# A change to a kernel

A Trainium2 kernel in raw Bass. Each change is traced through the code before it is run; then its result is given, and at the end why.

## The inputs

From the reference program:

~~~python
kernel_name = 'mk_dlrm_tower_d1_rec_r8_c8d416'
~~~

The reference program's inputs, by name, type and shape:

~~~text
dense_ctx: float32 [512, 16]
ids: int32 [512, 39]
tbl_0: float32 [1000, 16]
tbl_1: float32 [1250, 16]
tbl_2: float32 [125000, 16]
tbl_3: float32 [1250, 16]
tbl_4: float32 [1000, 16]
tbl_5: float32 [1250, 16]
tbl_6: float32 [1250, 16]
tbl_7: float32 [125000, 16]
tbl_8: float32 [1250, 16]
tbl_9: float32 [125000, 16]
tbl_10: float32 [125000, 16]
tbl_11: float32 [125000, 16]
tbl_12: float32 [12500, 16]
tbl_13: float32 [1000, 16]
tbl_14: float32 [125000, 16]
tbl_15: float32 [125000, 16]
tbl_16: float32 [12500, 16]
tbl_17: float32 [1000, 16]
tbl_18: float32 [1250, 16]
tbl_19: float32 [125000, 16]
tbl_20: float32 [1250, 16]
tbl_21: float32 [125000, 16]
tbl_22: float32 [12500, 16]
tbl_23: float32 [1250, 16]
tbl_24: float32 [12500, 16]
tbl_25: float32 [125000, 16]
tbl_26: float32 [1000, 16]
tbl_27: float32 [1000, 16]
tbl_28: float32 [1250, 16]
tbl_29: float32 [1000, 16]
tbl_30: float32 [1250, 16]
tbl_31: float32 [12500, 16]
tbl_32: float32 [1000, 16]
tbl_33: float32 [1250, 16]
tbl_34: float32 [1000, 16]
tbl_35: float32 [125000, 16]
tbl_36: float32 [1000, 16]
tbl_37: float32 [1000, 16]
tbl_38: float32 [125000, 16]
W_top1: float32 [400, 512]
b_top1: float32 [512]
W_top2: float32 [512, 256]
b_top2: float32 [256]
W_top3: float32 [256, 1]
L0_rec_W0: float32 [128, 1521]
L0_rec_b0: float32 [128]
L0_rec_W1: float32 [128, 4992]
L0_rec_b1: float32 [128]
L0_rec_W2: float32 [128, 4992]
L0_rec_b2: float32 [128]
~~~

## The kernel

This version passes the check below. Parts that the changes do not touch are left out, as marked.

~~~python
from contextlib import ExitStack
import concourse.bass as bass
from concourse import mybir
ALU = mybir.AluOpType
ACT = mybir.ActivationFunctionType
AX_X = mybir.AxisListType.X
AX_XY = mybir.AxisListType.XY
F32 = mybir.dt.float32
F32R = mybir.dt.float32r
I32 = mybir.dt.int32
P = 128
B = 512
F = 39
D = 16
H = 128
TB = P // D
TILES = B // TB
QT = 4
QB = QT * TB
QN = QT * P
QUADS = TILES // QT
SHIFTS = (F + 1) // 2
SPC = 3
CHUNKS = -(-SHIFTS // SPC)
REP = SPC * F
XROWS = REP + CHUNKS - 1
FPG = P // QB
GATHERS = -(-F // FPG)
DG = 4
DI = D // DG
SIZES = [4, 4, 4, 4, 4, 4, 4, 4, 3, 4]
FIRST = [sum(SIZES[:g]) for g in range(len(SIZES))]
GROUPS = len(SIZES)
YBANKS = 5
KIND = "AADAADAADA"
DVE_GROUPS = [g for g in range(GROUPS) if KIND[g] == "D"]
ACT_GROUPS = [g for g in range(GROUPS) if KIND[g] == "A"]
DVE_STEPS = sum(SIZES[g] for g in DVE_GROUPS)
DVE_DONE = {g: sum(SIZES[x] for x in DVE_GROUPS if x <= g) for g in DVE_GROUPS}
ACT_STEPS = len(ACT_GROUPS)
SLOT = [4, 0, 6, 2, 8, 11, 13]
ADDED = [(0, 1), (2, 3)]
EARLY = slice(4, 10)
EARLY_FIRST = slice(0, 10)
LATE = [slice(10, 16), slice(11, 17)]
ACCS = [10, 16]
BIASED = 15
PAIRS = 17
REDUCTIONS = 2
MULTIPLIED_IN = {(0, 0): [2], (0, 1): [3], (1, 0): [4], (1, 1): [5], (2, 0): [6]}
MULTIPLIED_AHEAD = {(3, 1): [0, 1]}
GATHERED_IN = {(0, 1): range(0, 2), (1, 1): range(2, 4), (2, 1): range(4, 8), (3, 0): range(8, 9),
               (3, 1): range(9, GATHERS)}
REPEATED_IN = (1, 1)
TURNED_AFTER, KEPT_AFTER = (2, 4), (2, 6)
THIRD_TURNED_AFTER, THIRD_KEPT_AFTER = (2, 9), (3, 0)
SUMMED_AFTER = {(0, 2): 0, (0, 5): 1, (0, 8): 2, (1, 1): 3, (1, 8): 4, (2, 8): 5, (3, 2): 6}
SECOND_SUMMED_AFTER = {(1, 9): 0, (2, 1): 1, (2, 3): 2, (2, 5): 3, (2, 7): 4, (3, 0): 5, (3, 2): 6}
FIRST_SUMMED_AFTER = {2: [0], 3: [1], 4: [2], 5: [3], 6: [4], 7: [5, 6]}
SECOND_REGROUPED_AFTER, SECOND_TURNED_AFTER, SECOND_KEPT_AFTER = 3, 7, 7
SUM_D_AFTER = 6
MLP_AFTER = {(0, 3): (0, 0), (1, 3): (1, 0), (2, 3): (0, 1), (3, 3): (1, 1)}
TURNS = ([("w2", g) for g in range(GROUPS)] + [("w1", g) for g in range(4)] + [("w0", 0), ("w0", 1)]
         + [("w1", g) for g in range(4, GROUPS)] + [("dense", 0)])
SPLIT_TURNS = [n for n, (what, g) in enumerate(TURNS) if what == "w1"]
W0_PARTS = 3
W2_PARTS = GROUPS // 2
SYM = F + CHUNKS - 1
def wait(engine, semaphore, value):
    if value > 0:
        engine.wait_ge(semaphore, value)
def gather_rows(g):
    return QB * min(FPG, F - FPG * g)
def laid_through(q):
    return 16 * FPG * DG * (q - 1)
def chunk_rows(c):
    return F * sum(c + CHUNKS * a < SHIFTS for a in range(SPC))
def build(nc, dense_ctx, ids, bases, table, W_top1, b_top1, W_top2, b_top2, W_top3, W0, b0, W1, b1, W2, b2, out):
    K1 = W_top1.shape[0]
    M1 = W_top1.shape[1]
    M2 = W_top2.shape[1]
    C = dense_ctx.shape[1]
    MC1, MC2 = M1 // P, M2 // P
    w2t_dram = nc.dram_tensor("w2t_dram", (P, F * H), F32, kind="Internal").ap()
    with ExitStack() as ctx:
        def sb(name, shape, dt=F32):
            return ctx.enter_context(nc.sbuf_tensor(name, shape, dt))
        def sem(name):
            return ctx.enter_context(nc.semaphore(name))
        ps_y = ctx.enter_context(nc.psum_tensor("ps_y", [P, YBANKS, 512], F32))
        ps_x1 = ctx.enter_context(nc.psum_tensor("ps_x1", [P, 512], F32))
        ps_tr = ctx.enter_context(nc.psum_tensor("ps_tr", [P, 512], F32))
        ps_g = ctx.enter_context(nc.psum_tensor("ps_g", [P, 512], F32))
        ps_h1 = [ps_tr[:], ps_x1[:], ps_y[:, 0, :], ps_y[:, 1, :]]
        ps_r3 = ps_y[:, 2, :]
        ps_h2 = [ps_y[:, 3, :], ps_y[:, 4, :]]
        ps_out = ps_g[0:1, :]
        w1_hi = sb("w1_hi", [P, F * H], F32R)
        w1_lo = sb("w1_lo", [P, F * H], F32R)
        w0t = sb("w0t", [P, CHUNKS, H])
        g_all = sb("g_all", [P, F + 1, B])
        room = sb("room", [P, (CHUNKS + 3) * QN])
        bz = room[:, 0:CHUNKS * QN].rearrange("p (c n) -> p c n", n=QN)
        xa = room[:, CHUNKS * QN:(CHUNKS + 1) * QN]
        x0 = room[:, (CHUNKS + 1) * QN:(CHUNKS + 3) * QN].rearrange("p (a n) -> p a n", n=QN)
        w2t = room[:, 0:F * H]
        ids_all = sb("ids_all", [P, QUADS * GATHERS], I32)
        base = sb("base", [P, GATHERS], I32)
        index = sb("index", [P, 2, GATHERS], I32)
# ... lines 110 to 112 left out
        ident = sb("ident", [P, P])
        mask = sb("mask", [P, TB])
        x1_hi = sb("x1_hi", [P, 2, QN], F32R)
        x1_lo = sb("x1_lo", [P, 2, QN], F32R)
        xt = sb("xt", [P, 2, QT, F])
        bd = sb("bd", [P, 2, QT, F + 1, TB])
        prod = sb("prod", [P, PAIRS, H, 2])
        x2 = sb("x2", [P, 2, H])
        r1 = sb("r1", [P, B])
        dense_t = sb("dense_t", [C, B])
        wt2 = sb("wt2", [P, MC1, M2])
# ... lines 124 to 126 left out
        b02_sum = columns[:, 2:4]
        bt1 = columns[:, 4:4 + MC1]
        bt2 = columns[:, 4 + MC1:4 + MC1 + MC2]
        wt3 = columns[:, 4 + MC1 + MC2:]
        r3 = w0t[:].rearrange("p c h -> p (c h)")[:, 0:B]
        flat_prod = prod[:].rearrange("p n h l -> p (n h l)")
        y_row = flat_prod[:, 0:B]
        w0_sym = flat_prod[:, 0:CHUNKS * REP]
        wt1 = emb_room[:].rearrange("p (c m) -> p c m", m=M1)
        flat_g = g_all[:].rearrange("p j b -> p (j b)")
        w1_in = flat_g[:, 0:F * H]
        w2_in = flat_g[:, F * H:2 * F * H]
        w2_out = flat_g[:, 2 * F * H:3 * F * H]
        w0_in = flat_g[:, 3 * F * H + B:3 * F * H + B + F * F]
        dense_at = 3 * F * H + B + F * F
        dense_in = flat_g[:, dense_at:dense_at + B // P * C].rearrange("p (c d) -> p c d", d=C)
# ... lines 143 to 145 left out
        h1 = g_all
        h2 = g_all[:, MC1:MC1 + MC2, :]
# ... lines 148 to 150 left out
        w1_ld = [sem(f"w1_ld_{g}") for g in range(GROUPS)]
        w2_ld = [sem(f"w2_ld_{n}") for n in range(W2_PARTS)]
# ... lines 153 to 164 left out
        prep_tr, prep_act, prep_dve = sem("prep_tr"), sem("prep_act"), sem("prep_dve")
        w2_saved = sem("w2_saved")
        laid_out = sem("laid_out")
        emb_made = sem("emb_made")
        emb_turned, x0_made = sem("emb_turned"), sem("x0_made")
# ... lines 170 to 173 left out
        z_made, z_used = sem("z_made"), sem("z_used")
        x1_hi_made, x1_lo_made = sem("x1_hi_made"), sem("x1_lo_made")
        xt_turned, xt_made, bd_made = sem("xt_turned"), sem("xt_made"), sem("bd_made")
        y_made = sem("y_made")
        dve_step, act_step, pool_step = sem("dve_step"), sem("act_step"), sem("pool_step")
        reduced = sem("reduced")
        g_summed, g_kept = sem("g_summed"), sem("g_kept")
        late_w2, late_mlp = sem("late_w2"), sem("late_mlp")
        r1_made = sem("r1_made")
        r1_done, r3_summed, r3_made = sem("r1_done"), sem("r3_summed"), sem("r3_made")
        h1_summed, h1_made = sem("h1_summed"), sem("h1_made")
        h2_summed, h2_made = sem("h2_summed"), sem("h2_made")
        y_summed, y_out, stored = sem("y_summed"), sem("y_out"), sem("stored")
        block = ctx.enter_context(nc.Block())
        def share_rest(queue, a):
            at = -CHUNKS * a % F
            queue.dma_start(xa[F * a:F * (a + 1), P:], x0[at:at + F, 0, P:]).then_inc(first_shared, 16)
        def cut_rest(queue, c):
            n = chunk_rows(c)
            queue.dma_start(bz[0:n, c, P:], x0[c:c + n, 0, P:]).then_inc(first_window[c], 16)
# ... lines 194 to 200 left out
        def _(sp):
            def lay_out(q):
                wait(sp, gathered[q % 2], 16 * GATHERS * (q // 2 + 1))
                wait(sp, emb_turned, q)
                for f in range(FPG):
                    n = len(range(f, F, FPG))
                    src = rows[QB * f:QB * (f + 1), q % 2, 0:n, :]
                    for e in range(DG):
                        sp.dma_start(packed[QB * e:QB * (e + 1), f:F:FPG, :],
                                     src[:, :, DI * e:DI * (e + 1)]).then_inc(laid_out, 16)
            def share_rows(q, landed):
                wait(sp, z_made, CHUNKS * q)
                for a in range(SPC):
                    at = -CHUNKS * a % F
                    sp.dma_start(xa[F * a:F * (a + 1), :], x0[at:at + F, q % 2, :]).then_inc(landed, 16)
            def cut_window(q, c, landed):
                wait(sp, z_used, CHUNKS * (q - 1) + c + 1)
                n = chunk_rows(c)
                sp.dma_start(bz[0:n, c, :], x0[c:c + n, q % 2, :]).then_inc(landed, 16)
            sp.dma_start(ids_all[:], ids).then_inc(ids_ld, 16)
            sp.dma_start(dense_in, dense_ctx.rearrange("(c p) d -> p c d", p=P)).then_inc(dense_ld, 16)
            for dst, src in ((b0_col[:], b0), (b2_col[:], b2)):
                sp.dma_start(dst, src.rearrange("(c p) -> p c", p=P),
                             allow_slow_non_contiguous=True).then_inc(small_ld, 16)
            sp.dma_start(b1_row[:], b1.rearrange("(a h) -> a h", a=1).broadcast_to([P, H])).then_inc(small_ld, 16)
            for n in range(W2_PARTS):
                cols = slice(FIRST[2 * n] * H, (FIRST[2 * n + 1] + SIZES[2 * n + 1]) * H)
                sp.dma_start(w2_in[:, cols], W2[:, cols]).then_inc(w2_ld[n], 16)
            for g in range(GROUPS):
                cols = slice(FIRST[g] * H, (FIRST[g] + SIZES[g]) * H)
                sp.dma_start(w1_in[:, cols], W1[:, cols]).then_inc(w1_ld[g], 16)
            sp.wait_ge(x0_made, 1)
            for a in range(SPC):
                share_rest(sp, a)
            for c in range(1, CHUNKS, 2):
                cut_rest(sp, c)
            sp.wait_ge(prep_act, len(TURNS))
            sp.dma_start(w2t_dram, w2_out).then_inc(w2_saved, 16)
            for q in range(1, QUADS):
                sp.wait_ge(x0_made, q + 1)
                share_rows(q, shared[q % 2])
                for c in range(1, CHUNKS):
                    cut_window(q, c, cut[q % 2])
                if q + 1 < QUADS:
                    lay_out(q + 1)
                if q == 2:
                    for dst, src in ((bt1[:], b_top1), (bt2[:], b_top2)):
                        sp.dma_start(dst, src.rearrange("(c p) -> p c", p=P),
                                     allow_slow_non_contiguous=True).then_inc(late_mlp, 16)
                    sp.dma_start(wt3[:], W_top3.rearrange("(c p) a -> p (c a)", p=P),
                                 allow_slow_non_contiguous=True).then_inc(late_mlp, 16)
            sp.wait_ge(emb_turned, QUADS)
            sp.dma_start(wt1[:, 0:K1 // P, :],
                         W_top1[0:K1 // P * P, :].rearrange("(c p) m -> p c m", p=P)).then_inc(late_mlp, 16)
            sp.dma_start(wt1[0:C, K1 // P, :], W_top1[K1 // P * P:K1, :]).then_inc(late_mlp, 16)
            sp.dma_start(wt2[:], W_top2.rearrange("(c p) m -> p c m", p=P)).then_inc(late_mlp, 16)
            sp.wait_ge(w2_saved, 16)
            sp.wait_ge(z_used, CHUNKS * QUADS)
            sp.wait_ge(xt_turned, QUADS)
            sp.dma_start(w2t, w2t_dram).then_inc(late_w2, 16)
            sp.wait_ge(y_out, 1)
            sp.dma_start(out.rearrange("b a -> a b"), y_row[0:1, :]).then_inc(stored, 16)
            sp.wait_ge(stored, 16)
        @block.gpsimd
        def _(pool):
            def make_index(q):
                wait(pool, laid_out, laid_through(q - 2) if q > 3 else 0)
                if q == 2:
                    pool.wait_ge(regrouped_dve, 1)
                    pool.wait_ge(regrouped_act, 1)
                if q == 3:
                    pool.wait_ge(regrouped_pool, 1)
                    pool.wait_ge(regrouped_act, 2)
                nc.gpsimd.tensor_tensor(index[:, q % 2, :], ids_all[:, q * GATHERS:(q + 1) * GATHERS], base[:],
                                        ALU.add).then_inc(index_made, 1)
                wait(pool, index_made, q + 1)
# ... lines 277 to 353 left out
        def _(act):
# ... lines 355 to 359 left out
            def keep_x0(q):
                wait(act, z_made, CHUNKS * (q - 1))
                wait(act, emb_turned, q + 1)
                dst = x0[0:XROWS, q % 2, :].rearrange("p (t d b) -> p d t b", d=D, b=TB)
                src = ps_tr[0:XROWS].rearrange("p (d t b) -> p d t b", d=D, b=TB)
                nc.scalar.copy(dst, src).then_inc(x0_made, 1)
# ... lines 366 to 370 left out
            def keep_x1(q):
                wait(act, y_made, GROUPS * QT * (q - 1))
                wait(act, z_used, CHUNKS * (q + 1))
                nc.scalar.activation(x1_hi[:, q % 2, :], ps_x1[:], ACT.Identity,
                                     bias=b0_col[:, 0:1]).then_inc(x1_hi_made, 1)
            def keep_turn(n):
                act.wait_ge(prep_tr, n + 1)
                bank = ps_y[:, n % YBANKS, :]
                what, g = TURNS[n]
                if what in ("w1", "w2"):
                    cols = slice(FIRST[g] * H, (FIRST[g] + SIZES[g]) * H)
                    dst, src = (w1_hi if what == "w1" else w2_out)[:, cols], bank[:, 0:SIZES[g] * H]
                elif what == "w0":
                    c = 4 * g
                    full = [x for x in range(c, min(c + 4, CHUNKS)) if chunk_rows(x) == REP]
# ... lines 386 to 421 left out
            def scale(T, g):
                k = ACT_GROUPS.index(g)
                q, ti = T // QT, T % QT
                wait(act, reduced, REDUCTIONS * (T - 1) + (1 if k < 5 else 2))
                wait(act, y_made, GROUPS * T + g + 1)
                for m in range(SIZES[g]):
                    ins = nc.scalar.activation(prod[:, SLOT[k] + m // 2, :, m % 2], ps_y[:, g % YBANKS, m * H:(m + 1) * H],
                                               ACT.Copy, scale=xt[:, q % 2, ti, FIRST[g] + m:FIRST[g] + m + 1])
                ins.then_inc(act_step, 1)
            def keep_g(T):
                if T == 0:
                    act.wait_ge(w2_saved, 16)
                wait(act, g_summed, T + 1)
                src = ps_g[:, 0:(F + 1) * TB].rearrange("p (j b) -> p j b", b=TB)
                nc.scalar.copy(g_all[:, :, T * TB:(T + 1) * TB], src).then_inc(g_kept, 1)
            for T in range(TILES):
                q, ti = T // QT, T % QT
                if ti == 0:
                    act.wait_ge(xt_made, q + 1)
                for g in ACT_GROUPS:
                    scale(T, g)
# ... lines 443 to 456 left out
                        keep_x0(q + 2)
                    if g == 7 and T > 0:
                        keep_g(T - 1)
            keep_g(TILES - 1)
            act.wait_ge(bsum_made, 1)
            act.wait_ge(r3_summed, 1)
            nc.scalar.activation(r3, ps_r3, ACT.Identity, bias=b02_sum[:, 1:2]).then_inc(r3_made, 1)
            for m in range(MC1):
                act.wait_ge(h1_summed, m + 1)
                nc.scalar.activation(h1[:, m, :], ps_h1[m], ACT.Relu, bias=bt1[:, m:m + 1]).then_inc(h1_made, 1)
            for m in range(MC2):
                act.wait_ge(h2_summed, m + 1)
                nc.scalar.activation(h2[:, m, :], ps_h2[m], ACT.Relu, bias=bt2[:, m:m + 1]).then_inc(h2_made, 1)
            act.wait_ge(y_summed, 1)
            nc.scalar.copy(y_row[0:1, :], ps_out).then_inc(y_out, 1)
        @block.vector
        def _(dve):
            dve.wait_ge(ident_made, 1)
# ... lines 475 to 497 left out
            def sym_rows(at, chunks, n):
                src = sym[:, at:at + 1]
                return bass.AP(src.tensor, src.offset, [list(src.ap[0]), [F, chunks], [F + 1, n]])
# ... lines 501 to 506 left out
            def spread(q):
                wait(dve, g_summed, QT * (q - 1))
                wait(dve, xt_made, q + 1)
                src = ps_tr[:, 0:QT * (F + 1)].rearrange("p (t j) -> p t j", t=QT)[:, :, 0:F]
                nc.vector.tensor_tensor(bd[:, q % 2, :, 0:F, :],
                                        src[:, :, :, None].broadcast_to([P, QT, F, TB]),
                                        mask[:, None, None, :].broadcast_to([P, QT, F, TB]),
                                        ALU.mult).then_inc(bd_made, 1)
# ... lines 515 to 519 left out
            def sum_x1(q):
                nc.vector.tensor_reduce(r1[:, QB * q:QB * (q + 1)].rearrange("p (t b) -> p t b", b=TB),
                                        ps_x1[:].rearrange("p (t d b) -> p t b d", d=D, b=TB), AX_X,
                                        ALU.add).then_inc(r1_made, 1)
            for n in SPLIT_TURNS:
                what, g = TURNS[n]
                dve.wait_ge(prep_act, n + 1)
                cols = slice(FIRST[g] * H, (FIRST[g] + SIZES[g]) * H)
                nc.vector.tensor_tensor(w1_lo[:, cols], ps_y[:, n % YBANKS, 0:SIZES[g] * H], w1_hi[:, cols],
                                        ALU.subtract).then_inc(prep_dve, 1)
            dve.wait_ge(gathered[0], 16 * GATHERS)
            for f in range(FPG // 2):
# ... lines 532 to 565 left out
            def scale_and_sum(T, g):
                q, ti = T // QT, T % QT
                dve.wait_ge(y_made, GROUPS * T + g + 1)
                for m in range(SIZES[g]):
                    done = DVE_DONE[g] - SIZES[g] + m
                    a = prod[:, ACCS[T % 2], :, done % 2]
                    y = ps_y[:, g % YBANKS, m * H:(m + 1) * H]
                    x = xt[:, q % 2, ti, FIRST[g] + m:FIRST[g] + m + 1]
                    wait(dve, dve_step, DVE_STEPS * T + done - 1)
                    if done < 2:
                        ins = nc.vector.tensor_scalar(a, y, x, None, ALU.mult)
                    else:
                        ins = nc.vector.scalar_tensor_tensor(out=a, in0=y, scalar=x, in1=a, op0=ALU.mult, op1=ALU.add)
                    ins.then_inc(dve_step, 1)
# ... lines 580 to 585 left out
            def reduce_late(T):
                dve.wait_ge(act_step, ACT_STEPS * (T + 1))
                dve.wait_ge(dve_step, DVE_STEPS * (T + 1))
                dve.wait_ge(reduced, REDUCTIONS * T + 1)
                wait(dve, g_summed, T - 1)
                nc.vector.tensor_reduce(x2[:, T % 2, :], prod[:, LATE[T % 2]].rearrange("p n h l -> p h n l"), AX_XY,
                                        ALU.add).then_inc(reduced, 1)
# ... lines 593 to 595 left out
            for T in range(TILES):
# ... lines 597 to 617 left out
                scale_and_sum(T, DVE_GROUPS[2])
                if ti == 1 and q + 1 < QUADS:
                    spread(q + 1)
                if T == TILES - QT:
                    dve.wait_ge(bsum_made, 1)
                    dve.wait_ge(r1_made, QUADS)
                    nc.vector.tensor_scalar(r1[:], r1[:], b02_sum[:, 0:1], None, ALU.add).then_inc(r1_done, 1)
            reduce_late(TILES - 1)
        @block.tensor
        def _(pe):
            def turn_rows(q):
                pe.wait_ge(emb_made, q + 1)
                wait(pe, bd_made, q)
                for d in range(DI):
                    ins = nc.tensor.transpose(ps_tr[0:XROWS, d * P:(d + 1) * P], packed[:, :, d], ident[:])
                ins.then_inc(emb_turned, 1)
            def turn_x(q):
                pe.wait_ge(x0_made, q + 1)
                for t in range(QT):
                    ins = nc.tensor.transpose(ps_tr[:, t * (F + 1):t * (F + 1) + F],
                                              x0[0:F, q % 2, t * P:(t + 1) * P], ident[0:F, 0:F])
                ins.then_inc(xt_turned, 1)
            def layer0(q, c):
                r = chunk_rows(c)
                if c == 0:
                    wait(pe, x1_lo_made, q)
                    wait(pe, r1_made, q)
                pe.wait_ge(z_made, CHUNKS * q + c + 1)
                nc.tensor.matmul(ps_x1[:], w0t[0:r, c, :], bz[0:r, c, :], start=c == 0,
                                 stop=c == CHUNKS - 1).then_inc(z_used, 1)
            def turn_prep(n):
                if n >= YBANKS:
                    pe.wait_ge(prep_act, n - YBANKS + 1)
                    if n - YBANKS in SPLIT_TURNS:
                        pe.wait_ge(prep_dve, SPLIT_TURNS.index(n - YBANKS) + 1)
                bank = ps_y[:, n % YBANKS, :]
                what, g = TURNS[n]
                if what in ("w1", "w2"):
                    pe.wait_ge(w1_ld[g] if what == "w1" else w2_ld[g // 2], 16)
                if what in ("w1", "w2"):
                    src = w1_in if what == "w1" else w2_in
                    for m in range(SIZES[g]):
                        j = FIRST[g] + m
                        ins = nc.tensor.transpose(bank[:, m * H:(m + 1) * H], src[:, j * H:(j + 1) * H], ident[:])
                elif what == "w0":
                    pe.wait_ge(w0_summed, 1)
                    for c in range(4 * g, min(4 * g + 4, CHUNKS)):
# ... lines 665 to 702 left out
            def layer1(T, g):
                h, ti = T // QT % 2, T % QT
                n = slice(ti * P, (ti + 1) * P)
                before, t = (g - YBANKS, T) if g >= YBANKS else (g + YBANKS, T - 1)
                if KIND[before] == "D":
                    wait(pe, dve_step, DVE_STEPS * t + DVE_DONE[before])
                else:
                    wait(pe, act_step, ACT_STEPS * t + ACT_GROUPS.index(before) + 1)
                cols = slice(FIRST[g] * H, (FIRST[g] + SIZES[g]) * H)
                y = ps_y[:, g % YBANKS, 0:SIZES[g] * H]
                hi, lo = x1_hi[:, h, n], x1_lo[:, h, n]
                nc.tensor.matmul(y, hi, w1_hi[:, cols], start=True, stop=False)
                nc.tensor.matmul(y, hi, w1_lo[:, cols], start=False, stop=False)
                nc.tensor.matmul(y, lo, w1_hi[:, cols], start=False, stop=True).then_inc(y_made, 1)
            def known_mlp1(m, part):
                if (m, part) == (0, 0):
                    pe.wait_ge(late_mlp, 16 * 6)
                    pe.wait_ge(bd_made, QUADS)
                    pe.wait_ge(x1_lo_made, QUADS)
                    pe.wait_ge(r1_made, QUADS)
                if (m, part) == (0, 1):
                    pe.wait_ge(r1_done, 1)
                w, z = (wt1[0:C, 3, m * P:(m + 1) * P], dense_t[:]) if part == 0 else (wt1[:, 0, m * P:(m + 1) * P], r1[:])
                nc.tensor.matmul(ps_h1[m], w, z, start=part == 0, stop=False)
            def sum_d(T):
                pe.wait_ge(reduced, REDUCTIONS * (T + 1))
                pe.wait_ge(bd_made, T // QT + 1)
                wait(pe, g_kept, T)
                nc.tensor.matmul(ps_g[:, 0:(F + 1) * TB], x2[:, T % 2, :],
                                 bd[:, T // QT % 2, T % QT].rearrange("p j b -> p (j b)"),
                                 start=True, stop=True).then_inc(g_summed, 1)
            for T in range(TILES):
# ... lines 735 to 738 left out
                elif T == 1 or ti == 0:
                    pe.wait_ge(x1_lo_made, q + 1)
                for g in range(GROUPS):
                    layer1(T, g)
                    if nxt and (ti, g) == (1, 4):
                        turn_x(q + 1)
                    if g == SUM_D_AFTER and T > 0:
                        sum_d(T - 1)
                    if T == 0:
                        for c in FIRST_SUMMED_AFTER.get(g, ()):
# ... lines 749 to 753 left out
                    order = SUMMED_AFTER if q > 0 else SECOND_SUMMED_AFTER
                    if nxt and (ti, g) in order:
                        layer0(q + 1, order[ti, g])
                    if not nxt and (ti, g) in MLP_AFTER:
                        known_mlp1(*MLP_AFTER[ti, g])
            for m in range(2, MC1):
                if m == 2:
                    pe.wait_ge(dve_step, DVE_STEPS * (TILES - 1) + DVE_DONE[YBANKS])
                else:
                    pe.wait_ge(act_step, ACT_STEPS * (TILES - 1) + ACT_GROUPS.index(YBANKS + 1) + 1)
                for part in range(2):
                    known_mlp1(m, part)
            sum_d(TILES - 1)
            pe.wait_ge(late_w2, 16)
            pe.wait_ge(g_kept, TILES)
            pe.wait_ge(act_step, ACT_STEPS * TILES)
            for j in range(F):
                ins = nc.tensor.matmul(ps_r3, w2t[:, j * H:(j + 1) * H], g_all[:, j, :], start=j == 0, stop=j == F - 1)
            ins.then_inc(r3_summed, 1)
            for m in range(MC1):
                nc.tensor.matmul(ps_h1[m], wt1[:, 1, m * P:(m + 1) * P], g_all[:, F, :], start=False, stop=False)
            pe.wait_ge(r3_made, 1)
            for m in range(MC1):
                nc.tensor.matmul(ps_h1[m], wt1[:, 2, m * P:(m + 1) * P], r3, start=False,
                                 stop=True).then_inc(h1_summed, 1)
            for half in (range(MC1 - 1), range(MC1 - 1, MC1)):
                for m in range(MC2):
                    for c in half:
                        if m == 0:
                            pe.wait_ge(h1_made, c + 1)
                        ins = nc.tensor.matmul(ps_h2[m], wt2[:, c, m * P:(m + 1) * P], h1[:, c, :],
                                               start=c == 0, stop=c == MC1 - 1)
                    if MC1 - 1 in half:
                        ins.then_inc(h2_summed, 1)
            for m in range(MC2):
                pe.wait_ge(h2_made, m + 1)
                ins = nc.tensor.matmul(ps_out, wt3[:, m:m + 1], h2[:, m, :], start=m == 0, stop=m == MC2 - 1)
            ins.then_inc(y_summed, 1)
_TABLES = [f"tbl_{f}" for f in range(F)]
_REST = ["W_top1", "b_top1", "W_top2", "b_top2", "W_top3", "L0_rec_W0", "L0_rec_b0", "L0_rec_W1", "L0_rec_b1",
         "L0_rec_W2", "L0_rec_b2"]
def kernel(**inputs):
# ... lines 796 to 811 left out
    for name, a in laid_out.items():
        a = _np.ascontiguousarray(a)
        arrays[f"in_{name}"] = a
        aps[name] = nc.dram_tensor(f"in_{name}", a.shape, _mybir.dt.from_np(a.dtype), kind="ExternalInput").ap()
    out = nc.dram_tensor("out_y", (B, 1), F32, kind="ExternalOutput").ap()
# ... lines 817 to 820 left out
~~~

## The check

Each version is built for the chip and then run in the instruction-level simulator with its race detector on. The run must end, and the outputs must be finite and agree with the reference within bounds. A version can fail by a data race, a semaphore race, a deadlock, NaN or inf, wrong values, a read of memory that it has not written, or a refusal by the build. The simulator fills memory that was never written with NaN and refuses most reads of bytes that still belong to an earlier tile.

## Change 1, to the kernel above

~~~diff
--- before.py
+++ after.py
@@ -59,12 +59,22 @@
 FIRST_SUMMED_AFTER = {2: [0], 3: [1], 4: [2], 5: [3], 6: [4], 7: [5, 6]}
 SECOND_REGROUPED_AFTER, SECOND_TURNED_AFTER, SECOND_KEPT_AFTER = 3, 7, 7
 SUM_D_AFTER = 6
-MLP_AFTER = {(0, 3): (0, 0), (1, 3): (1, 0), (2, 3): (0, 1), (3, 3): (1, 1)}
-TURNS = ([("w2", g) for g in range(GROUPS)] + [("w1", g) for g in range(4)] + [("w0", 0), ("w0", 1)]
-         + [("w1", g) for g in range(4, GROUPS)] + [("dense", 0)])
+TURNS = ([("w1", g) for g in range(4)] + [("w0", 0), ("w0", 1)] + [("w1", g) for g in range(4, GROUPS)]
+         + [("dense", 0)])
+PREP_BANKS = YBANKS + 2
 SPLIT_TURNS = [n for n, (what, g) in enumerate(TURNS) if what == "w1"]
 W0_PARTS = 3
-W2_PARTS = GROUPS // 2
+W2_SIZE = 4
+W2_GROUPS = -(-F // W2_SIZE)
+W2_PARTS = W2_GROUPS // 2
+W2_TURNED_IN = {QT * (n // 2 + 1 + n % 2) + (0 if n % 2 else 3): n for n in range(W2_GROUPS)}
+W2_TURNED_AFTER = 4
+W2_SAVED_BEHIND = 4
+HALF = B // 2
+PAIR = 2
+STEPS = -(-F // PAIR)
+RING = 4
+H1_AFTER, H2_AFTER, OUT_AFTER = STEPS + 3, STEPS + 8, STEPS + 13
 SYM = F + CHUNKS - 1
 def wait(engine, semaphore, value):
     if value > 0:
@@ -81,7 +91,8 @@
     M2 = W_top2.shape[1]
     C = dense_ctx.shape[1]
     MC1, MC2 = M1 // P, M2 // P
-    w2t_dram = nc.dram_tensor("w2t_dram", (P, F * H), F32, kind="Internal").ap()
+    w2_dram = [nc.dram_tensor(f"w2_{what}_dram", (P, W2_GROUPS * W2_SIZE * H), F32, kind="Internal").ap()
+               for what in ("hi", "lo")]
     with ExitStack() as ctx:
         def sb(name, shape, dt=F32):
             return ctx.enter_context(nc.sbuf_tensor(name, shape, dt))
@@ -92,9 +103,11 @@
         ps_tr = ctx.enter_context(nc.psum_tensor("ps_tr", [P, 512], F32))
         ps_g = ctx.enter_context(nc.psum_tensor("ps_g", [P, 512], F32))
         ps_h1 = [ps_tr[:], ps_x1[:], ps_y[:, 0, :], ps_y[:, 1, :]]
-        ps_r3 = ps_y[:, 2, :]
-        ps_h2 = [ps_y[:, 3, :], ps_y[:, 4, :]]
+        ps_r3 = [ps_y[:, 2, 0:HALF], ps_y[:, 4, 0:HALF]]
+        ps_h2 = [[ps_y[:, 3, 0:HALF], ps_y[:, 3, HALF:]], [ps_y[:, 2, 0:HALF], ps_y[:, 3, 0:HALF]]]
         ps_out = ps_g[0:1, :]
+        def prep_bank(n):
+            return (ps_y[:, n % PREP_BANKS, :] if n % PREP_BANKS < YBANKS else (ps_x1, ps_g)[n % PREP_BANKS - YBANKS])
         w1_hi = sb("w1_hi", [P, F * H], F32R)
         w1_lo = sb("w1_lo", [P, F * H], F32R)
         w0t = sb("w0t", [P, CHUNKS, H])
@@ -103,7 +116,7 @@
         bz = room[:, 0:CHUNKS * QN].rearrange("p (c n) -> p c n", n=QN)
         xa = room[:, CHUNKS * QN:(CHUNKS + 1) * QN]
         x0 = room[:, (CHUNKS + 1) * QN:(CHUNKS + 3) * QN].rearrange("p (a n) -> p a n", n=QN)
-        w2t = room[:, 0:F * H]
+        w2_hi, w2_lo = w1_hi, w1_lo
         ids_all = sb("ids_all", [P, QUADS * GATHERS], I32)
         base = sb("base", [P, GATHERS], I32)
         index = sb("index", [P, 2, GATHERS], I32)
@@ -114,6 +127,8 @@
         mask = sb("mask", [P, TB])
         x1_hi = sb("x1_hi", [P, 2, QN], F32R)
         x1_lo = sb("x1_lo", [P, 2, QN], F32R)
+        g_hi = sb("g_hi", [P, RING, PAIR * HALF], F32R)
+        g_lo = [x[:, par, :] for par in range(2) for x in (x1_hi, x1_lo)]
         xt = sb("xt", [P, 2, QT, F])
         bd = sb("bd", [P, 2, QT, F + 1, TB])
         prod = sb("prod", [P, PAIRS, H, 2])
@@ -135,8 +150,10 @@
         wt1 = emb_room[:].rearrange("p (c m) -> p c m", m=M1)
         flat_g = g_all[:].rearrange("p j b -> p (j b)")
         w1_in = flat_g[:, 0:F * H]
-        w2_in = flat_g[:, F * H:2 * F * H]
-        w2_out = flat_g[:, 2 * F * H:3 * F * H]
+        w2_rows = W2_SIZE * H // HALF
+        def w2_home(low, g, n=1):
+            at = (0 if low else W2_GROUPS * w2_rows) + w2_rows * g
+            return g_all[:, at:at + w2_rows * n, HALF:]
         w0_in = flat_g[:, 3 * F * H + B:3 * F * H + B + F * F]
         dense_at = 3 * F * H + B + F * F
         dense_in = flat_g[:, dense_at:dense_at + B // P * C].rearrange("p (c d) -> p c d", d=C)
@@ -178,9 +195,12 @@
         dve_step, act_step, pool_step = sem("dve_step"), sem("act_step"), sem("pool_step")
         reduced = sem("reduced")
         g_summed, g_kept = sem("g_summed"), sem("g_kept")
-        late_w2, late_mlp = sem("late_w2"), sem("late_mlp")
+        w2_turned, w2_hi_made, w2_lo_made = sem("w2_turned"), sem("w2_hi_made"), sem("w2_lo_made")
+        late_mlp = sem("late_mlp")
+        late_w2 = [sem(f"late_w2_{n}") for n in range(GROUPS // 2)]
+        g_hi_made, g_lo_made, g_used = sem("g_hi_made"), sem("g_lo_made"), sem("g_used")
         r1_made = sem("r1_made")
-        r1_done, r3_summed, r3_made = sem("r1_done"), sem("r3_summed"), sem("r3_made")
+        r1_done, r3_made = sem("r1_done"), sem("r3_made")
         h1_summed, h1_made = sem("h1_summed"), sem("h1_made")
         h2_summed, h2_made = sem("h2_summed"), sem("h2_made")
         y_summed, y_out, stored = sem("y_summed"), sem("y_out"), sem("stored")
@@ -223,9 +243,6 @@
                 sp.dma_start(dst, src.rearrange("(c p) -> p c", p=P),
                              allow_slow_non_contiguous=True).then_inc(small_ld, 16)
             sp.dma_start(b1_row[:], b1.rearrange("(a h) -> a h", a=1).broadcast_to([P, H])).then_inc(small_ld, 16)
-            for n in range(W2_PARTS):
-                cols = slice(FIRST[2 * n] * H, (FIRST[2 * n + 1] + SIZES[2 * n + 1]) * H)
-                sp.dma_start(w2_in[:, cols], W2[:, cols]).then_inc(w2_ld[n], 16)
             for g in range(GROUPS):
                 cols = slice(FIRST[g] * H, (FIRST[g] + SIZES[g]) * H)
                 sp.dma_start(w1_in[:, cols], W1[:, cols]).then_inc(w1_ld[g], 16)
@@ -234,8 +251,22 @@
                 share_rest(sp, a)
             for c in range(1, CHUNKS, 2):
                 cut_rest(sp, c)
-            sp.wait_ge(prep_act, len(TURNS))
-            sp.dma_start(w2t_dram, w2_out).then_inc(w2_saved, 16)
+            def load_w2(n):
+                cols = 2 * W2_SIZE * H
+                have = min(F * H - cols * n, cols)
+                full = have // HALF
+                dst = w2_home(True, 2 * n, 2)
+                sp.dma_start(dst[:, 0:full, :],
+                             W2[:, cols * n:cols * n + full * HALF].rearrange("p (r c) -> p r c", c=HALF)).then_inc(w2_ld[n], 16)
+                if have > full * HALF:
+                    sp.dma_start(dst[:, full, 0:have - full * HALF],
+                                 W2[:, cols * n + full * HALF:cols * n + have]).then_inc(w2_ld[n], 16)
+            def save_w2(n):
+                sp.wait_ge(w2_lo_made, 2 * n + 2)
+                cols = slice(2 * W2_SIZE * H * n, 2 * W2_SIZE * H * (n + 1))
+                for low in range(2):
+                    sp.dma_start(w2_dram[low][:, cols].rearrange("p (r c) -> p r c", c=HALF),
+                                 w2_home(low, 2 * n, 2)).then_inc(w2_saved, 16)
             for q in range(1, QUADS):
                 sp.wait_ge(x0_made, q + 1)
                 share_rows(q, shared[q % 2])
@@ -243,6 +274,12 @@
                     cut_window(q, c, cut[q % 2])
                 if q + 1 < QUADS:
                     lay_out(q + 1)
+                if q <= W2_PARTS:
+                    if q == 1:
+                        sp.wait_ge(prep_tr, len(TURNS))
+                    load_w2(q - 1)
+                if 0 <= q - W2_SAVED_BEHIND < W2_PARTS:
+                    save_w2(q - W2_SAVED_BEHIND)
                 if q == 2:
                     for dst, src in ((bt1[:], b_top1), (bt2[:], b_top2)):
                         sp.dma_start(dst, src.rearrange("(c p) -> p c", p=P),
@@ -254,13 +291,17 @@
                          W_top1[0:K1 // P * P, :].rearrange("(c p) m -> p c m", p=P)).then_inc(late_mlp, 16)
             sp.dma_start(wt1[0:C, K1 // P, :], W_top1[K1 // P * P:K1, :]).then_inc(late_mlp, 16)
             sp.dma_start(wt2[:], W_top2.rearrange("(c p) m -> p c m", p=P)).then_inc(late_mlp, 16)
-            sp.wait_ge(w2_saved, 16)
-            sp.wait_ge(z_used, CHUNKS * QUADS)
-            sp.wait_ge(xt_turned, QUADS)
-            sp.dma_start(w2t, w2t_dram).then_inc(late_w2, 16)
-            sp.wait_ge(y_out, 1)
-            sp.dma_start(out.rearrange("b a -> a b"), y_row[0:1, :]).then_inc(stored, 16)
-            sp.wait_ge(stored, 16)
+            sp.wait_ge(w2_saved, 32 * W2_PARTS)
+            for n in range(GROUPS // 2):
+                sp.wait_ge(y_made, GROUPS * (TILES - 1) + 2 * n + 2)
+                cols = slice(FIRST[2 * n] * H, (FIRST[2 * n + 1] + SIZES[2 * n + 1]) * H)
+                for low, dst in enumerate((w2_hi, w2_lo)):
+                    sp.dma_start(dst[:, cols].bitcast(F32), w2_dram[low][:, cols]).then_inc(late_w2[n], 16)
+            for half in range(2):
+                n = slice(HALF * half, HALF * (half + 1))
+                sp.wait_ge(y_out, half + 1)
+                sp.dma_start(out.rearrange("b a -> a b")[:, n], y_row[0:1, n]).then_inc(stored, 16)
+            sp.wait_ge(stored, 32)
         @block.gpsimd
         def _(pool):
             def make_index(q):
@@ -375,11 +416,11 @@
                                      bias=b0_col[:, 0:1]).then_inc(x1_hi_made, 1)
             def keep_turn(n):
                 act.wait_ge(prep_tr, n + 1)
-                bank = ps_y[:, n % YBANKS, :]
+                bank = prep_bank(n)
                 what, g = TURNS[n]
-                if what in ("w1", "w2"):
+                if what == "w1":
                     cols = slice(FIRST[g] * H, (FIRST[g] + SIZES[g]) * H)
-                    dst, src = (w1_hi if what == "w1" else w2_out)[:, cols], bank[:, 0:SIZES[g] * H]
+                    dst, src = w1_hi[:, cols], bank[:, 0:SIZES[g] * H]
                 elif what == "w0":
                     c = 4 * g
                     full = [x for x in range(c, min(c + 4, CHUNKS)) if chunk_rows(x) == REP]
@@ -429,8 +470,8 @@
                                                ACT.Copy, scale=xt[:, q % 2, ti, FIRST[g] + m:FIRST[g] + m + 1])
                 ins.then_inc(act_step, 1)
             def keep_g(T):
-                if T == 0:
-                    act.wait_ge(w2_saved, 16)
+                if T == TILES // 2:
+                    act.wait_ge(w2_saved, 32 * W2_PARTS)
                 wait(act, g_summed, T + 1)
                 src = ps_g[:, 0:(F + 1) * TB].rearrange("p (j b) -> p j b", b=TB)
                 nc.scalar.copy(g_all[:, :, T * TB:(T + 1) * TB], src).then_inc(g_kept, 1)
@@ -457,18 +498,52 @@
                         keep_x0(q + 2)
                     if g == 7 and T > 0:
                         keep_g(T - 1)
-            keep_g(TILES - 1)
+                    if g == 6 and T in W2_TURNED_IN:
+                        n = W2_TURNED_IN[T]
+                        act.wait_ge(w2_turned, n + 1)
+                        nc.scalar.copy(w2_home(False, n).bitcast(F32R),
+                                       ps_tr[:].rearrange("p (r c) -> p r c", c=HALF)).then_inc(w2_hi_made, 1)
+            def high_part(u):
+                half, first = u // STEPS, u % STEPS * PAIR
+                n = min(PAIR, F - first)
+                wait(act, g_used, u - RING + 1)
+                nc.scalar.copy(g_hi[:, u % RING, 0:n * HALF].rearrange("p (j b) -> p j b", b=HALF),
+                               g_all[:, first:first + n, HALF * half:HALF * (half + 1)]).then_inc(g_hi_made, 1)
+            def keep_r3(half):
+                n = slice(HALF * half, HALF * (half + 1))
+                act.wait_ge(g_used, STEPS * (half + 1))
+                nc.scalar.activation(r3[:, n], ps_r3[half], ACT.Identity, bias=b02_sum[:, 1:2]).then_inc(r3_made, 1)
+            def keep_h1(half):
+                n = slice(HALF * half, HALF * (half + 1))
+                for m in range(MC1):
+                    act.wait_ge(h1_summed, MC1 * half + m + 1)
+                    nc.scalar.activation(h1[:, m, n], ps_h1[m][:, n], ACT.Relu, bias=bt1[:, m:m + 1]).then_inc(h1_made, 1)
+            def keep_h2(half):
+                n = slice(HALF * half, HALF * (half + 1))
+                for m in range(MC2):
+                    act.wait_ge(h2_summed, MC2 if half == 0 else MC2 + m + 1)
+                    nc.scalar.activation(h2[:, m, n], ps_h2[half][m], ACT.Relu, bias=bt2[:, m:m + 1]).then_inc(h2_made, 1)
+            def keep_y(half):
+                n = slice(HALF * half, HALF * (half + 1))
+                act.wait_ge(y_summed, half + 1)
+                nc.scalar.copy(y_row[0:1, n], ps_out[:, n]).then_inc(y_out, 1)
             act.wait_ge(bsum_made, 1)
-            act.wait_ge(r3_summed, 1)
-            nc.scalar.activation(r3, ps_r3, ACT.Identity, bias=b02_sum[:, 1:2]).then_inc(r3_made, 1)
-            for m in range(MC1):
-                act.wait_ge(h1_summed, m + 1)
-                nc.scalar.activation(h1[:, m, :], ps_h1[m], ACT.Relu, bias=bt1[:, m:m + 1]).then_inc(h1_made, 1)
-            for m in range(MC2):
-                act.wait_ge(h2_summed, m + 1)
-                nc.scalar.activation(h2[:, m, :], ps_h2[m], ACT.Relu, bias=bt2[:, m:m + 1]).then_inc(h2_made, 1)
-            act.wait_ge(y_summed, 1)
-            nc.scalar.copy(y_row[0:1, :], ps_out).then_inc(y_out, 1)
+            for u in range(2 * STEPS):
+                if u == RING:
+                    keep_g(TILES - 1)
+                if u == H1_AFTER + 1:
+                    keep_r3(0)
+                high_part(u)
+                if u == H1_AFTER + RING:
+                    keep_h1(0)
+                if u == H2_AFTER + RING:
+                    keep_h2(0)
+                if u == OUT_AFTER + RING:
+                    keep_y(0)
+            keep_r3(1)
+            keep_h1(1)
+            keep_h2(1)
+            keep_y(1)
         @block.vector
         def _(dve):
             dve.wait_ge(ident_made, 1)
@@ -525,7 +600,7 @@
                 what, g = TURNS[n]
                 dve.wait_ge(prep_act, n + 1)
                 cols = slice(FIRST[g] * H, (FIRST[g] + SIZES[g]) * H)
-                nc.vector.tensor_tensor(w1_lo[:, cols], ps_y[:, n % YBANKS, 0:SIZES[g] * H], w1_hi[:, cols],
+                nc.vector.tensor_tensor(w1_lo[:, cols], prep_bank(n)[:, 0:SIZES[g] * H], w1_hi[:, cols],
                                         ALU.subtract).then_inc(prep_dve, 1)
             dve.wait_ge(gathered[0], 16 * GATHERS)
             for f in range(FPG // 2):
@@ -618,11 +693,27 @@
                 scale_and_sum(T, DVE_GROUPS[2])
                 if ti == 1 and q + 1 < QUADS:
                     spread(q + 1)
+                if T in W2_TURNED_IN:
+                    n = W2_TURNED_IN[T]
+                    dve.wait_ge(w2_hi_made, n + 1)
+                    nc.vector.tensor_tensor(w2_home(True, n).bitcast(F32R),
+                                            ps_tr[:].rearrange("p (r c) -> p r c", c=HALF),
+                                            w2_home(False, n), ALU.subtract).then_inc(w2_lo_made, 1)
                 if T == TILES - QT:
                     dve.wait_ge(bsum_made, 1)
                     dve.wait_ge(r1_made, QUADS)
                     nc.vector.tensor_scalar(r1[:], r1[:], b02_sum[:, 0:1], None, ALU.add).then_inc(r1_done, 1)
             reduce_late(TILES - 1)
+            for u in range(2 * STEPS):
+                half, first = u // STEPS, u % STEPS * PAIR
+                n = min(PAIR, F - first)
+                if u < RING:
+                    dve.wait_ge(y_made, GROUPS * (TILES - (QT if u < 2 else 0)))
+                dve.wait_ge(g_hi_made, u + 1)
+                nc.vector.tensor_tensor(g_lo[u % RING][:, 0:n * HALF].rearrange("p (j b) -> p j b", b=HALF),
+                                        g_all[:, first:first + n, HALF * half:HALF * (half + 1)],
+                                        g_hi[:, u % RING, 0:n * HALF].bitcast(F32).rearrange("p (j b) -> p j b", b=HALF),
+                                        ALU.subtract).then_inc(g_lo_made, 1)
         @block.tensor
         def _(pe):
             def turn_rows(q):
@@ -633,10 +724,22 @@
                 ins.then_inc(emb_turned, 1)
             def turn_x(q):
                 pe.wait_ge(x0_made, q + 1)
+                wait(pe, w2_lo_made, sum(T <= QT * (q - 1) for T in W2_TURNED_IN))
                 for t in range(QT):
                     ins = nc.tensor.transpose(ps_tr[:, t * (F + 1):t * (F + 1) + F],
                                               x0[0:F, q % 2, t * P:(t + 1) * P], ident[0:F, 0:F])
                 ins.then_inc(xt_turned, 1)
+            def turn_w2(T):
+                n = W2_TURNED_IN[T]
+                if n % 2 == 0:
+                    pe.wait_ge(w2_ld[n // 2], 16 if n // 2 < W2_PARTS - 1 else 32)
+                pe.wait_ge(x0_made, T // QT + 3 if n % 2 == 0 else T // QT + 2)
+                wait(pe, w2_lo_made, n)
+                src = w2_home(True, n)
+                for m in range(min(W2_SIZE, F - W2_SIZE * n)):
+                    ins = nc.tensor.transpose(ps_tr[:, m * H:(m + 1) * H],
+                                              src[:, m // 2, m % 2 * H:(m % 2 + 1) * H], ident[:])
+                ins.then_inc(w2_turned, 1)
             def layer0(q, c):
                 r = chunk_rows(c)
                 if c == 0:
@@ -646,19 +749,17 @@
                 nc.tensor.matmul(ps_x1[:], w0t[0:r, c, :], bz[0:r, c, :], start=c == 0,
                                  stop=c == CHUNKS - 1).then_inc(z_used, 1)
             def turn_prep(n):
-                if n >= YBANKS:
-                    pe.wait_ge(prep_act, n - YBANKS + 1)
-                    if n - YBANKS in SPLIT_TURNS:
-                        pe.wait_ge(prep_dve, SPLIT_TURNS.index(n - YBANKS) + 1)
-                bank = ps_y[:, n % YBANKS, :]
+                if n >= PREP_BANKS:
+                    pe.wait_ge(prep_act, n - PREP_BANKS + 1)
+                    if n - PREP_BANKS in SPLIT_TURNS:
+                        pe.wait_ge(prep_dve, SPLIT_TURNS.index(n - PREP_BANKS) + 1)
+                bank = prep_bank(n)
                 what, g = TURNS[n]
-                if what in ("w1", "w2"):
-                    pe.wait_ge(w1_ld[g] if what == "w1" else w2_ld[g // 2], 16)
-                if what in ("w1", "w2"):
-                    src = w1_in if what == "w1" else w2_in
+                if what == "w1":
+                    pe.wait_ge(w1_ld[g], 16)
                     for m in range(SIZES[g]):
                         j = FIRST[g] + m
-                        ins = nc.tensor.transpose(bank[:, m * H:(m + 1) * H], src[:, j * H:(j + 1) * H], ident[:])
+                        ins = nc.tensor.transpose(bank[:, m * H:(m + 1) * H], w1_in[:, j * H:(j + 1) * H], ident[:])
                 elif what == "w0":
                     pe.wait_ge(w0_summed, 1)
                     for c in range(4 * g, min(4 * g + 4, CHUNKS)):
@@ -714,16 +815,17 @@
                 nc.tensor.matmul(y, hi, w1_hi[:, cols], start=True, stop=False)
                 nc.tensor.matmul(y, hi, w1_lo[:, cols], start=False, stop=False)
                 nc.tensor.matmul(y, lo, w1_hi[:, cols], start=False, stop=True).then_inc(y_made, 1)
-            def known_mlp1(m, part):
-                if (m, part) == (0, 0):
-                    pe.wait_ge(late_mlp, 16 * 6)
-                    pe.wait_ge(bd_made, QUADS)
-                    pe.wait_ge(x1_lo_made, QUADS)
-                    pe.wait_ge(r1_made, QUADS)
-                if (m, part) == (0, 1):
-                    pe.wait_ge(r1_done, 1)
-                w, z = (wt1[0:C, 3, m * P:(m + 1) * P], dense_t[:]) if part == 0 else (wt1[:, 0, m * P:(m + 1) * P], r1[:])
-                nc.tensor.matmul(ps_h1[m], w, z, start=part == 0, stop=False)
+            def known_mlp1(half):
+                n = slice(HALF * half, HALF * (half + 1))
+                pe.wait_ge(late_mlp, 16 * 6)
+                pe.wait_ge(r1_done, 1)
+                if half == 1:
+                    pe.wait_ge(g_kept, TILES)
+                    pe.wait_ge(h1_made, MC1)
+                for m in range(MC1):
+                    nc.tensor.matmul(ps_h1[m][:, n], wt1[0:C, 3, m * P:(m + 1) * P], dense_t[:, n], start=True, stop=False)
+                    for part, z in ((0, r1), (1, g_all[:, F, :])):
+                        nc.tensor.matmul(ps_h1[m][:, n], wt1[:, part, m * P:(m + 1) * P], z[:, n], start=False, stop=False)
             def sum_d(T):
                 pe.wait_ge(reduced, REDUCTIONS * (T + 1))
                 pe.wait_ge(bd_made, T // QT + 1)
@@ -742,6 +844,8 @@
                     layer1(T, g)
                     if nxt and (ti, g) == (1, 4):
                         turn_x(q + 1)
+                    if T in W2_TURNED_IN and g == W2_TURNED_AFTER:
+                        turn_w2(T)
                     if g == SUM_D_AFTER and T > 0:
                         sum_d(T - 1)
                     if T == 0:
@@ -754,41 +858,59 @@
                     order = SUMMED_AFTER if q > 0 else SECOND_SUMMED_AFTER
                     if nxt and (ti, g) in order:
                         layer0(q + 1, order[ti, g])
-                    if not nxt and (ti, g) in MLP_AFTER:
-                        known_mlp1(*MLP_AFTER[ti, g])
-            for m in range(2, MC1):
-                if m == 2:
-                    pe.wait_ge(dve_step, DVE_STEPS * (TILES - 1) + DVE_DONE[YBANKS])
-                else:
-                    pe.wait_ge(act_step, ACT_STEPS * (TILES - 1) + ACT_GROUPS.index(YBANKS + 1) + 1)
-                for part in range(2):
-                    known_mlp1(m, part)
+            pe.wait_ge(dve_step, DVE_STEPS * (TILES - 1) + DVE_DONE[YBANKS])
+            pe.wait_ge(act_step, ACT_STEPS * (TILES - 1) + ACT_GROUPS.index(YBANKS + 1) + 1)
+            known_mlp1(0)
             sum_d(TILES - 1)
-            pe.wait_ge(late_w2, 16)
-            pe.wait_ge(g_kept, TILES)
-            pe.wait_ge(act_step, ACT_STEPS * TILES)
-            for j in range(F):
-                ins = nc.tensor.matmul(ps_r3, w2t[:, j * H:(j + 1) * H], g_all[:, j, :], start=j == 0, stop=j == F - 1)
-            ins.then_inc(r3_summed, 1)
-            for m in range(MC1):
-                nc.tensor.matmul(ps_h1[m], wt1[:, 1, m * P:(m + 1) * P], g_all[:, F, :], start=False, stop=False)
-            pe.wait_ge(r3_made, 1)
-            for m in range(MC1):
-                nc.tensor.matmul(ps_h1[m], wt1[:, 2, m * P:(m + 1) * P], r3, start=False,
-                                 stop=True).then_inc(h1_summed, 1)
-            for half in (range(MC1 - 1), range(MC1 - 1, MC1)):
+            def r3_part(half):
+                n = slice(HALF * half, HALF * (half + 1))
+                pe.wait_ge(r3_made, half + 1)
+                for m in range(MC1):
+                    nc.tensor.matmul(ps_h1[m][:, n], wt1[:, 2, m * P:(m + 1) * P], r3[:, n], start=False,
+                                     stop=True).then_inc(h1_summed, 1)
+            def mlp2_product(half, c, m):
+                n = slice(HALF * half, HALF * (half + 1))
+                return nc.tensor.matmul(ps_h2[half][m], wt2[:, c, m * P:(m + 1) * P], h1[:, c, n],
+                                        start=c == 0, stop=c == MC1 - 1)
+            def mlp3(half):
+                n = slice(HALF * half, HALF * (half + 1))
                 for m in range(MC2):
-                    for c in half:
-                        if m == 0:
-                            pe.wait_ge(h1_made, c + 1)
-                        ins = nc.tensor.matmul(ps_h2[m], wt2[:, c, m * P:(m + 1) * P], h1[:, c, :],
-                                               start=c == 0, stop=c == MC1 - 1)
-                    if MC1 - 1 in half:
+                    pe.wait_ge(h2_made, MC2 * half + m + 1)
+                    ins = nc.tensor.matmul(ps_out[:, n], wt3[:, m:m + 1], h2[:, m, n], start=m == 0, stop=m == MC2 - 1)
+                ins.then_inc(y_summed, 1)
+            for u in range(2 * STEPS):
+                half, first = u // STEPS, u % STEPS * PAIR
+                pe.wait_ge(g_lo_made, u + 1)
+                for j in range(first, min(first + PAIR, F)):
+                    if half == 0:
+                        part = next(n for n in range(GROUPS // 2) if j < FIRST[2 * n + 1] + SIZES[2 * n + 1])
+                        pe.wait_ge(late_w2[part], 32)
+                    hi = g_hi[:, u % RING, (j - first) * HALF:(j - first + 1) * HALF]
+                    lo = g_lo[u % RING][:, (j - first) * HALF:(j - first + 1) * HALF]
+                    w_hi, w_lo = w2_hi[:, j * H:(j + 1) * H], w2_lo[:, j * H:(j + 1) * H]
+                    nc.tensor.matmul(ps_r3[half], w_hi, hi, start=j == 0, stop=False)
+                    nc.tensor.matmul(ps_r3[half], w_lo, hi, start=False, stop=False)
+                    ins = nc.tensor.matmul(ps_r3[half], w_hi, lo, start=False, stop=j == F - 1)
+                ins.then_inc(g_used, 1)
+                if u == H1_AFTER:
+                    r3_part(0)
+                if u == H2_AFTER:
+                    pe.wait_ge(h1_made, MC1)
+                    for m in range(MC2):
+                        for c in range(MC1):
+                            ins = mlp2_product(0, c, m)
                         ins.then_inc(h2_summed, 1)
-            for m in range(MC2):
-                pe.wait_ge(h2_made, m + 1)
-                ins = nc.tensor.matmul(ps_out, wt3[:, m:m + 1], h2[:, m, :], start=m == 0, stop=m == MC2 - 1)
-            ins.then_inc(y_summed, 1)
+                if u == OUT_AFTER:
+                    mlp3(0)
+                    known_mlp1(1)
+            r3_part(1)
+            for c in range(MC1):
+                pe.wait_ge(h1_made, MC1 + c + 1)
+                for m in range(MC2):
+                    ins = mlp2_product(1, c, m)
+                    if c == MC1 - 1:
+                        ins.then_inc(h2_summed, 1)
+            mlp3(1)
 _TABLES = [f"tbl_{f}" for f in range(F)]
 _REST = ["W_top1", "b_top1", "W_top2", "b_top2", "W_top3", "L0_rec_W0", "L0_rec_b0", "L0_rec_W1", "L0_rec_b1",
          "L0_rec_W2", "L0_rec_b2"]
~~~

### Trace

1. The hunks, in order.
- Constants: `TURNS` loses the w2 turns (13 turns). New are `PREP_BANKS` = 7, `W2_GROUPS` = 10, `HALF` = 256, `STEPS` = 20, `RING` = 4, `H1_AFTER`, `H2_AFTER`, `OUT_AFTER` = 23, 28, 33; `W2_PARTS` stays 5.
- `w2_dram`: two DRAM tensors of 5120 columns.
- `ps_r3` and `ps_h2` become halves of `ps_y` banks 2, 3, 4. `prep_bank` adds `ps_x1` and `ps_g`.
- `w2_hi`, `w2_lo` alias `w1_hi`, `w1_lo`. `g_hi` is new. `g_lo` reuses `x1_hi`, `x1_lo`.
- `w2_home`: rows of `g_all`, columns 256 onward, lo in rows 0-19, hi in rows 20-39.
- New semaphores: `w2_turned`, `w2_hi_made`, `w2_lo_made`, `late_w2[n]`, `g_hi_made`, `g_lo_made`, `g_used`.
- SP: `load_w2`, `save_w2`, a late reload, two output stores.
- ACT: `keep_g` wait moved, a W2 hi copy, a tail in halves.
- DVE: a W2 lo subtract, a `g_lo` loop.
- PE: `turn_x` wait, `turn_w2`, `turn_prep`, `known_mlp1(half)`, the tail.

2. Numbers. TB = 8, TILES = 64, QUADS = 16. `W2_TURNED_IN` keys are `4*(n//2+1+n%2) + (0 or 3)`: T = 7, 8, 11, 12, 15, 16, 19, 20, 23, 24 for n = 0..9.

3. Prep banks. Turns 5 and 12 use `ps_x1`, turn 6 (`("w1", 4)`) uses `ps_g`. Turn 12 waits `prep_act >= 6`, so turn 5 has been kept. Is `ps_x1` free when the first layer-0 sums write it? The printed call, `layer0(q + 1, order[ti, g])`, never has q = 0. The calls of `turn_prep`, the rest of `keep_turn` and the lines before tile 0 are left out, so this stays undecided. The next printed write of `ps_g` is that of `sum_d(0)`, behind `reduced >= 2` from DVE, whose queue ran the split of turn 6 earlier.

4. `load_w2`. For n = 0..3, have = 1024 and full = 4, one DMA. For n = 4, have = 4992 − 4096 = 896 and full = 3, plus a DMA of 128 columns into `dst[:, 3, 0:128]`, which is row 19, columns 256-383. That makes 32, matching `16 if n // 2 < W2_PARTS - 1 else 32`. The home overlaps `w1_in`, and `sp.wait_ge(prep_tr, len(TURNS))` puts the load behind every PE read of it. `w0_in` starts at flat 15488 (row 30, column 128), so the lo rows miss it.

5. `turn_w2` writes `ps_tr`. T = 7 (q = 1) waits `x0_made >= 4`. That is `keep_x0(3)`, the last reader of `ps_tr` before it; by the names `THIRD_KEPT_AFTER` = (2, 9), (3, 0) and `KEPT_AFTER` it is issued at T = 6 or early in T = 7, and the call site is partly left out. T = 8 waits `x0_made >= 4` and `w2_lo_made >= 1`, so ACT and DVE have finished with group 0. `turn_x(3)` at T = 9 waits `w2_lo_made >= sum(T <= 8)` = 2. `turn_rows(4)` follows `turn_x(3)` and `bd_made >= 4`. The bank is handed on in order.

6. ACT hi copy and DVE subtract. ACT waits `w2_turned >= n + 1`, and DVE waits `w2_hi_made >= n + 1`, so the two never read `ps_tr` together. For n = 9, `min(4, 39 − 36)` = 3 transposes fill columns 0-383. Both engines read all 512 columns. Columns 384-511 were written by `turn_rows` only on partitions `0:XROWS` = 123, but `turn_w2` for n = 8 wrote m = 3 on all 128 partitions, so the stale data is written and finite. The subtract overwrites all of row 19's half, so `save_w2(4)` reads only written bytes. The reload reads columns up to 4992 only, and the stale tail is dropped.

7. Saves. `save_w2(n)` runs at q = 4..8 behind `w2_lo_made >= 2n + 2`: n = 0 needs T = 8, n = 4 needs T = 24, both long past. Ten DMAs give 160 = `32 * W2_PARTS`, and both waits ask for the full count. `keep_g(32)` is the first to write column 256, and it holds the wait. Tiles 0-31 write columns 0-255 only. `keep_g(0)` loses its `w2_saved` wait, but it follows `g_summed >= 1`, which PE gives after all prep turns have read `w1_in`, `dense_in`.

8. Operand types. `w2_home(...).bitcast(F32R)` is an engine output, as `w1_hi` already is. The reload writes `dst[:, cols].bitcast(F32)` from an F32 source on SP, so no cast is asked for. The Trainium skill, DMA: Bandwidth & Descriptors, says a float32r destination always casts and needs GpSimd; the bitcast avoids that. Whether the build accepts a float32r matmul operand written that way, the Trainium skill does not say. SBUF grows by `g_hi`, 8 KiB per partition; allocations are left out and the total cannot be formed.

9. Reload over `w1_hi`. Part n waits `y_made >= 630 + 2n + 2`, the completion of groups 2n and 2n+1 of the last tile. PE waits `late_w2[part] >= 32`, both DMAs.

10. Rings. `high_part(u)` waits `g_used >= u − 3`. DVE writes `g_lo[u % 4]` behind `g_hi_made >= u + 1`, which inherits that wait. Slots 0, 1 are parity 0, last read in q = 14: `y_made >= 600`. Slots 2, 3 wait 640. `keep_g(63)` sits at u = 4, before half 1 reads at u = 20.

11. Does `keep_h1(0)` overwrite rows still needed? It writes `g_all` rows 0..MC1−1, columns 0-255, at ACT u = 27, after `h1_summed`, behind `r3_made >= 1` and `g_used >= 20`. Half 0 is consumed. `h2` half 0 is likewise.

12. First-layer groups. `known_mlp1(0)` starts four banks. `ps_y` banks 0, 1 are covered by the `dve_step` and `act_step` waits. It reads `g_all[:, F, 0:256]`, kept by T = 32, ordered through `sum_d`'s `g_kept` wait. `r3_part(0)` closes the groups at u = 23 and `known_mlp1(1)` restarts the same banks at u = 33 behind `h1_made >= MC1`. No open group loses its bits.

13. The removed block carried `pe.wait_ge(act_step, ACT_STEPS * TILES)`. `sum_d(63)` waits `reduced >= 128`, and `reduce_late(63)` waits `act_step >= 448` and `dve_step` in full. Banks 2, 3, 4 are therefore free before u = 0.

14. Second-layer banks. Half 0 runs m = 0 fully, then m = 1, in bank 3; the second start clears bits only after the first group ends, and `keep_h2(0)` waits for both (`h2_summed >= MC2`). Half 1 interleaves groups in banks 2 and 3, which are distinct. Bank 2 was read by `keep_r3(0)` and bank 3 by `keep_h2(0)`, both earlier on ACT than the awaited `h1_made`. `ps_out` half 1 is written behind `h2_made >= 3`, which ACT gives after `keep_y(0)`. `ps_out` half 0 follows `keep_g(63)` the same way.

15. Cycles in the tail? `keep_r3(0)` at ACT u = 24 follows `high_part(23)`, so PE passes u = 23 and gets `r3_made`. `keep_h1(0)` follows `high_part(27)`; PE u = 28 needs `high_part(28)`, needing `g_used >= 25`, already given. `keep_h2(0)` follows `high_part(32)`, and `mlp3(0)` needs `high_part(33)`, issued next. `keep_y(0)` at u = 37 waits on PE u = 33, reachable. `y_row` overlays `prod`, idle since `reduce_late(63)`.

16. Weighing. No printed line gives a certain fault. The open points are the prep use of `ps_x1` against the first layer-0 sums, SBUF space, and the float32r operand filled by DMA. The riskiest new access is `keep_g(32)` writing over the W2 home, closed by `act.wait_ge(w2_saved, 32 * W2_PARTS)`. The forecast is a pass.

Verdict before the run: it passes the check (chance of passing: 62 in 100).

### Result

The version passed the check. It also gave the right result on a Trainium2 chip.

## Why change 1 passed

A near version failed with a data race:

~~~text
PsumBankConflict: PSUM bank conflict (core 0): Activation READ(ps_y) and the earlier PE WRITE(ps_y) both use PSUM bank 3, partitions 0-31, and nothing orders them: the earlier instruction is PE instruction #2522 and engine Activation is only synchronized with PE instructions through #2518.
Prior Instruction I-10940 :  PE Matmult out=[dt.float32@ps_y_set+1792:[[2560, 128], [1, 256]]] in=[dt.float32@g_all_set+1536:[[20480, 128], [1, 256]], dt.float32@wt2_set+896:[[1024, 128], [1, 128]]] start_tensor_calc=False stop_tensor_calc=True tile_size=(128, 128) tile_position=(0, 0)  update:S[h2_summed]++1
[cut]
~~~

From that version to this one (the hunks that bear on the fault; 5 others are left out):

~~~diff
--- before.py
+++ after.py
@@ -523,5 +522,5 @@
                 n = slice(HALF * half, HALF * (half + 1))
                 for m in range(MC2):
-                    act.wait_ge(h2_summed, MC2 * half + m + 1)
+                    act.wait_ge(h2_summed, MC2 if half == 0 else MC2 + m + 1)
                     nc.scalar.activation(h2[:, m, n], ps_h2[half][m], ACT.Relu, bias=bt2[:, m:m + 1]).then_inc(h2_made, 1)
             def keep_y(half):
~~~

The tightest spot is `ps_h2`. For half 0 both accumulation groups sit in one bank: `ps_y[:, 3, 0:HALF]` and `ps_y[:, 3, HALF:]`. At `u == H2_AFTER` PE runs m = 0 to its end, increments `h2_summed`, then runs m = 1 in the same bank.

The deciding rule comes from the Trainium skill, PSUM — Partial Sum Buffer: two engines on one bank and quadrant collide even at different addresses, so the guard goes by bank.

The line that keeps it is `act.wait_ge(h2_summed, MC2 if half == 0 else MC2 + m + 1)`. ScalarE reads bank 3 only after both groups are complete. Half 1 uses banks 2 and 3 separately and may wait per group.

The near version waited for `MC2 * half + m + 1`, which is 1 for half 0, m = 0. The message matches: PE instruction #2522 writes bank 3 at `ps_y_set+1792` (3 × 512 + 256, the m = 1 columns) and increments `h2_summed`. Activation is synchronized only through #2518, four instructions earlier, which matches the four matmuls of m = 1 (`MC1` = 4) and places it at the end of m = 0. By that page such an overlap raises a hardware error; no chip run of that version is shown. In the kernel before the change, the per-group wait was safe because `ps_h2` used banks 3 and 4.

The trace in hindsight. Step 14 decided it: it saw both half-0 groups in bank 3 and closed the point with `keep_h2(0)` waiting for `h2_summed >= MC2`. Step 5 misquotes one constant: `THIRD_KEPT_AFTER` is (3, 0), and (2, 9) is `THIRD_TURNED_AFTER`. Step 3 was left open on left-out lines, step 5 rested on constant names for the call site of `keep_x0(3)`, and step 8 could not form the SBUF total or settle the float32r operand filled by DMA. The result settles these: the build accepted the space and the operand, the race detector raised nothing over `ps_x1` or `ps_tr`, and the chip run gave the right result. Step 16 named `keep_g(32)` as the riskiest access, whereas the near version broke at bank 3.

To carry over. When a change packs two matmul accumulation groups into one PSUM bank on the same partitions, check that the ScalarE or VectorE read of the first group waits for the last matmul into that bank, or that PE waits for that read before it starts the second group. A per-group wait carried over from a layout with one group per bank no longer suffices by itself.
